# A change to a kernel

A Trainium2 kernel in raw Bass. Each change is traced through the code before it is run; then its result is given, and at the end why.

## The inputs

From the reference program:

~~~python
kernel_name = 'mk_gnn_ffn_d2_gnn_r32_20dd61'
~~~

The reference program's inputs, by name, type and shape:

~~~text
x: float32 [3125, 256]
src: int32 [53125]
dst: int32 [53125]
edge_attr_4: float32 [53125, 4]
edge_attr_8: float32 [53125, 8]
node_vec1: float32 [3125, 1]
L0_gnn_eps: float32 [1]
L0_gnn_W1: float32 [256, 512]
L0_gnn_b1: float32 [512]
L0_gnn_W2: float32 [512, 256]
L0_gnn_b2: float32 [256]
L0_gnn_gamma: float32 [256]
L0_gnn_beta: float32 [256]
L0_ffn_gate_w: float32 [256, 16]
L0_ffn_gate_b: float32 [16]
L0_ffn_w1: float32 [16, 256, 512]
L0_ffn_b1: float32 [16, 512]
L0_ffn_w2: float32 [16, 512, 256]
L0_ffn_b2: float32 [16, 256]
L0_ffn_gamma: float32 [256]
L0_ffn_beta: float32 [256]
L1_gnn_sc_w0: float32 [64, 64]
L1_gnn_sc_w1: float32 [64, 64]
L1_gnn_lin1_w0: float32 [64, 64]
L1_gnn_lin1_w1: float32 [64, 64]
L1_gnn_fc_w1: float32 [8, 64]
L1_gnn_fc_w2: float32 [64, 256]
L1_gnn_lin2_w00: float32 [64, 64]
L1_gnn_lin2_w01: float32 [64, 64]
L1_gnn_lin2_w10: float32 [64, 64]
L1_gnn_lin2_w11: float32 [64, 64]
L1_ffn_W1: float32 [256, 1024]
L1_ffn_b1: float32 [1024]
L1_ffn_Wg: float32 [1024, 8]
L1_ffn_bg: float32 [8]
L1_ffn_Wd: float32 [8, 1024, 256]
L1_ffn_bd: float32 [8, 256]
~~~

## The kernel

This version passes the check below. Parts that the changes do not touch are left out, as marked.

~~~python
from contextlib import ExitStack
import math
import concourse.bass as bass
from concourse import mybir
N, D = 3125, 256
E = 53125
P = 125
T = N // P
G = 5
NG = T // G
W = G * P
CUTS = [(0, 313), (313, W)]
# ... lines 13 to 15 left out
REC = 16
DST, SRC = 12, 13
EB = 256
NEB = (E + T * (EB - 1)) // EB
SLOTS = 8
NEB = -(-NEB // SLOTS) * SLOTS
TOK = 128
EPS = 1e-5
MAGIC = 12582912.0
VALS = 128 * 6 + 800
OFF = 128 * 6
MUL = 64
# ... lines 28 to 30 left out
F32, BF16, I32, U32 = mybir.dt.float32, mybir.dt.bfloat16, mybir.dt.int32, mybir.dt.uint32
ALU, ACT, AX = mybir.AluOpType, mybir.ActivationFunctionType, mybir.AxisListType
ds = bass.ds
GNN_B1, GNN_B2, GNN_GAMMA, GNN_BETA, FFN0_B1, FFN1_B1 = 0, 4, 6, 8, 10, 74
VEC_ROWS = 82
# ... lines 36 to 39 left out
    def __init__(self, nc, name):
        self.nc, self.name, self.ctx, self.taken = nc, name, ExitStack(), []
# ... lines 42 to 51 left out
    def sb(self, name, shape, dt=F32):
        return self.ctx.enter_context(self.nc.sbuf_tensor(f"{self.name}_{name}", shape, dt))
    def ps(self, name, shape, dt=F32):
        return self.ctx.enter_context(self.nc.psum_tensor(f"{self.name}_ps_{name}", shape, dt))
    def sem(self, name):
        self.taken.append(self.nc.alloc_semaphore(f"{self.name}_{name}"))
        return self.taken[-1]
    def sems(self, name, n):
        return [self.sem(f"{name}{j}") for j in range(n)]
def load_inputs(nc, k):
    with Phase(nc, "load") as ph:
        rows = ph.sb("rows", [VEC_ROWS, 128])
        iota_i = ph.sb("iota_i", [128, N], I32)
        ps_cols = ph.ps("cols", [128, 128])
        loaded, zeroed, made = ph.sem("loaded"), ph.sem("zeroed"), ph.sem("made")
        cols_ready, copied = ph.sem("cols_ready"), ph.sem("copied")
        block = ph.ctx.enter_context(nc.Block())
# ... lines 69 to 111 left out
        def _(pe):
            pe.wait_ge(loaded, count)
            pe.wait_ge(made, 6)
            pe.transpose(ps_cols[:, 0:VEC_ROWS], rows[:, :], k.ident[0:VEC_ROWS, 0:VEC_ROWS]).then_inc(cols_ready, 1)
        @block.vector
        def _(dve):
            dve.memset(k.eps5[:, :], EPS).then_inc(copied, 1)
            dve.wait_ge(cols_ready, 1)
            dve.tensor_copy(k.cols[:, :], ps_cols[:, 0:VEC_ROWS]).then_inc(copied, 1)
            dve.wait_ge(made, 6)
            dve.tensor_copy(k.iota[:, :], iota_i[:, :]).then_inc(copied, 1)
            dve.wait_ge(loaded, count)
            dve.tensor_scalar(k.eps[:, :], k.eps[:, :], 1.0, None, ALU.add).then_inc(copied, 1)
def pass_on(eng, gate):
    eng.sem_inc(gate, 1)
class RowNorm:
    def __init__(self, ph):
        self.stats, self.mv = ph.sb("ln_stats", [128, T, 6]), ph.sb("ln_mv", [128, T, 2])
        self.std, self.rstd = ph.sb("ln_std", [128, T]), ph.sb("ln_rstd", [128, T])
        self.stats_done, self.mv_done = ph.sem("ln_stats_done"), ph.sem("ln_mv_done")
        self.std_done, self.rstd_done = ph.sem("ln_std_done"), ph.sem("ln_rstd_done")
        self.out_done = ph.sem("ln_out_done")
# ... lines 134 to 151 left out
    def __init__(self, ph):
        self.stats, self.mv = ph.sb("ln_stats", [128, G, 6]), ph.sb("ln_mv", [128, G, 2])
        self.std, self.rstd = ph.sb("ln_std", [128, G]), ph.sb("ln_rstd", [128, G])
        self.stats_done, self.mv_done = ph.sem("ln_stats_done"), ph.sem("ln_mv_done")
        self.std_done, self.rstd_done = ph.sem("ln_std_done"), ph.sem("ln_rstd_done")
        self.out_done, self.gate = ph.sem("ln_out_done"), ph.sem("ln_gate")
def group_stats(dve, k, ln, i, first=False):
# ... lines 159 to 180 left out
        stored, gate = ph.sem("stored"), ph.sem("gate")
        block = ph.ctx.enter_context(nc.Block())
        @block.vector
        def _(dve):
            norm_stats(dve, k, ln)
            with dve.Fori(0, NG) as i:
                for j in range(G):
                    norm_tile(dve, k, ln, i * G + j, row(k.xn_sb, i * G + j))
        @block.scalar
        def _(act):
            norm_root(act, k, ln)
        @block.sync
        def _(sp):
            with sp.Fori(0, NG) as i:
                sp.wait_ge(ln.out_done, i * G + G)
                pass_on(sp, gate)
                sp.dma_start(k.xn_dram[ds(i * W, W), :].rearrange("(j p) d -> p j d", p=P), k.xn_sb[0:P, ds(i * G, G), :])\
                  .then_inc(stored, 16)
            sp.wait_ge(stored, 16 * NG)
def sort_edges(nc, k):
    with ExitStack() as held:
        def sb(name, shape, dt=F32):
            return held.enter_context(nc.sbuf_tensor(f"edges_{name}", shape, dt))
        e = Kept()
        e.rec = sb("rec", [128, EC, REC])
        e.onehot = sb("onehot", [128, ER, T, EG], BF16)
        e.cum = sb("cum", [128, ER + 1, T * EG], BF16)
        e.base = sb("base", [128, T * EG])
# ... lines 209 to 223 left out
        ps_base = ph.ps("base", [128, BG])
# ... lines 225 to 230 left out
        block = ph.ctx.enter_context(nc.Block())
        @block.sync
        def _(sp):
            sp.dma_start(dst_i[0:P, :], k.dst.rearrange("(p c) -> p c", p=P)).then_inc(dst_in, 16)
            sp.wait_ge(next_set, 1)
            last = (P - 1) * EC
            sp.dma_start(next_i[0:P - 1, :], k.dst[1:last + 1].rearrange("(p c) -> p c", c=EC)).then_inc(next_in, 16)
            sp.dma_start(next_i[P - 1:P, 0:EC - 1], k.dst[last + 1:E].rearrange("(p c) -> p c", p=1)).then_inc(next_in, 16)
        @block.scalar
        def _(act):
            act.dma_start(src_i[0:P, :], k.src.rearrange("(p c) -> p c", p=P)).then_inc(other_in, 16)
            act.dma_start(ea4[0:P, :, :], k.edge_attr_4.rearrange("(p c) w -> p c w", p=P)).then_inc(other_in, 16)
            act.dma_start(ea8[0:P, :, :], k.edge_attr_8.rearrange("(p c) w -> p c w", p=P)).then_inc(other_in, 16)
            act.wait_ge(other_in, 48)
            act.activation(e.rec[0:P, :, 0:8], ea8[0:P, :, :], ACT.Copy).then_inc(fields, 1)
            act.activation(e.rec[0:P, :, 8:12], ea4[0:P, :, :], ACT.Copy).then_inc(fields, 1)
        @block.gpsimd
        def _(pool):
            pool.memset(next_i[:, :], N).then_inc(next_set, 1)
            pool.memset(e.rec[0:P, :, SRC + 1:REC], 0.0).then_inc(fields, 1)
# ... lines 251 to 266 left out
            def chain(ins):
                done[0] += 1
                ins.then_inc(step, 1)
                dve.wait_ge(step, done[0])
# ... lines 271 to 300 left out
def place_edges(nc, k, e):
    BG = T * EG
    with Phase(nc, "place") as ph:
# ... lines 304 to 306 left out
        row_st, idx_st = ph.sb("row_st", [128, G, REC]), ph.sb("idx_st", [128, G], I32)
# ... lines 308 to 310 left out
        shift, dshift = ph.sb("shift", [128, T]), ph.sb("dshift", [128, T])
        NC = -(-NEB // 128)
        number, cmp = ph.sb("number", [128, NC]), ph.sb("cmp", [128, NC, T])
        blk_f, blk_s, blk_t = ph.sb("blk_f", [128, NC]), ph.sb("blk_s", [128, NC]), ph.sb("blk_t", [128, 2, NC])
        ps_number, ps_table = ph.ps("number", [128, NC]), ph.ps("table", [1, 2, NC * 128])
# ... lines 316 to 320 left out
        tail_made, stored, tail_stored, gate = ph.sem("tail_made"), ph.sem("stored"), ph.sem("tail_stored"), ph.sem("gate")
        block = ph.ctx.enter_context(nc.Block())
# ... lines 323 to 391 left out
            def chain(ins):
                done[0] += 1
                ins.then_inc(step, 1)
                dve.wait_ge(step, done[0])
# ... lines 396 to 426 left out
def row(buf, at, lo=0, hi=None, parts=P):
    return buf[0:parts, ds(at, 1), lo:hi].rearrange("p o d -> p (o d)")
# ... lines 429 to 433 left out
        got = [[ph.sb(f"got{s}{u}", [128, D]) for u in range(2)] for s in range(SLOTS)]
        onehot = [ph.sb(f"onehot{s}", [128, 2, P]) for s in range(SLOTS)]
        ps_sum = [ph.ps(f"sum{s}", [128, D]) for s in range(SLOTS)]
        rec_in, got_in = ph.sems("rec_in", SLOTS), ph.sems("got_in", SLOTS)
        summed, added = ph.sem("summed"), ph.sem("added")
        masked, gate = ph.sem("masked"), ph.sem("gate")
        block = ph.ctx.enter_context(nc.Block())
# ... lines 441 to 497 left out
def gin_mlp(nc, k):
    HID = 512
    HC = HID // 128
    with Phase(nc, "gin") as ph:
# ... lines 502 to 504 left out
        hid = ph.sb("hid", [128, HC, W])
        h2 = ph.sb("h2", [128, 2, NG, W])
        stats = ph.sb("stats", [128, 2, 2 * NG, 6])
        mv, std, rstd = ph.sb("mv", [128, 2, 2]), ph.sb("std", [128, 2]), ph.sb("rstd", [128, 2])
        scale, shift = ph.sb("scale", [128, 2]), ph.sb("shift", [128, 2])
        bn = ph.sb("bn", [128, G, 2, P])
        ps_t = [ph.ps(f"t{s}", [128, 2, 128]) for s in range(2)]
# ... lines 512 to 518 stand in the diff
        step, bn_std, bn_ready = ph.sem("step"), ph.sem("bn_std"), ph.sem("bn_ready")
        bn_made, bn_turned, x_made, gate = ph.sem("bn_made"), ph.sem("bn_turned"), ph.sem("x_made"), ph.sem("gate")
        block = ph.ctx.enter_context(nc.Block())
        @block.sync
# ... lines 523 to 538 stand in the diff
                for j in range(G):
                    if not first:
                        dve.wait_ge(turned, i * G + j - G + 1)
                        pass_on(dve, gate)
                    dve.scalar_tensor_tensor(h[0:P, j, :], row(k.xn_sb, i * G + j), k.eps[0:P, 0:1], row(k.agg, i * G + j, 0, D),
                                             ALU.mult, ALU.add).then_inc(h_made, 1)
            def statistics(i):
                for c, (a, b) in enumerate(CUTS):
                    for m in range(2):
                        dve.wait_ge(out_made, i * 4 + 2 * c + m + 1)
                        pass_on(dve, gate)
                        dve.bn_stats(stats[:, m, ds(i * 2 + c, 1), :].rearrange("p o w -> p (o w)"),
                                     h2[:, m, ds(i, 1), a:b].rearrange("p o w -> p (o w)")).then_inc(step, 1)
# ... lines 552 to 557 left out
            def chain(ins):
                done[0] += 1
                ins.then_inc(step, 1)
                dve.wait_ge(step, done[0])
# ... lines 562 to 668 left out
                transposes_back(i)
def expert_blocks(n, picks):
# ... lines 671 to 677 stand in the diff
        def sb(what, shape, dt=F32):
# ... lines 679 to 689 stand in the diff
    chunks = [(c, min(128, width - c)) for c in range(0, width, 128)]
    with Phase(nc, f"{m.name}_slots") as ph:
        totals = ph.sb("totals", [128, len(chunks)])
        totals_b = ph.sb("totals_b", [128, len(chunks), 128])
        base, rank = ph.sb("base", [128, n, cols]), ph.sb("rank", [128, n, cols])
        start_e, count_e = ph.sb("start_e", [128, n + 1]), ph.sb("count_e", [128, n])
        blk_n, blk_end = ph.sb("blk_n", [128, n]), ph.sb("blk_end", [128, 2, n])
# ... lines 697 to 702 stand in the diff
        tot_ready, totb_ready, base_ready, rank_ready = (ph.sem(f"{x}_ready") for x in ("tot", "totb", "base", "rank"))
        step = ph.sem("step")
        block = ph.ctx.enter_context(nc.Block())
        flat = m.onehot[:, :, :].rearrange("p e c -> p (e c)")
        @block.tensor
        def _(pe):
            for c, (at, w) in enumerate(chunks):
                last = pe.matmul(ps_tot[0:w, c:c + 1], flat[0:P, at:at + w], k.ones[0:P, 0:1], start=True, stop=True)
            last.then_inc(tot_ready, 1)
            for c, (a, b) in enumerate(cuts):
# ... lines 713 to 715 left out
            for c, (a, b) in enumerate(cuts):
                for q, (at, w) in enumerate(chunks):
# ... lines 718 to 723 stand in the diff
            def chain(ins):
# ... lines 725 to 730 stand in the diff
                dve.tensor_copy(totals_b[0:w, c, :], totals[0:w, c:c + 1].to_broadcast([w, 128])).then_inc(totb_ready, 1)
            dve.wait_ge(base_ready, 1)
            flat_base, flat_rank = (x[:, :, :].rearrange("p e c -> p (e c)") for x in (base, rank))
# ... lines 734 to 750 left out
            chain(dve.tensor_tensor(base[:, :, :], base[:, :, :], pad[:, :].unsqueeze(2).to_broadcast([128, n, cols]), ALU.add))
            dve.wait_ge(rank_ready, 1)
            for c, (a, b) in enumerate(cuts):
# ... lines 754 to 840 stand in the diff
        n_w1 = S if m.own_w1 else 1
        w1 = [ph.sb(f"w1_{s}", [128, 2, m.hid]) for s in range(n_w1)]
        w2 = [ph.sb(f"w2_{s}", [128, HC, D]) for s in range(S)]
        rows = [ph.sb(f"rows{s}", [128, D]) for s in range(S)]
        rows_t = [ph.sb(f"rows_t{b}", [128, 2, TOK]) for b in range(2)]
        hid = [ph.sb(f"hid{b}", [128, HC, TOK]) for b in range(2)]
        res = [ph.sb(f"res{s}", [128, D]) for s in range(S)]
# ... lines 848 to 850 left out
        ps_r = [ph.ps(f"r{b}", [128, D]) for b in range(2)]
        w1_in, w2_in, rows_in, stored = (ph.sems(x, S) for x in ("w1_in", "w2_in", "rows_in", "stored"))
        turned, kept, hid_sum, hid_made, res_sum, res_made = (
            ph.sem(x) for x in ("turned", "kept", "hid_sum", "hid_made", "res_sum", "res_made"))
        gate = ph.sem("gate")
        block = ph.ctx.enter_context(nc.Block())
        turns = m.blocks // S
        @block.sync
        def _(sp):
            if not m.own_w1:
                sp.dma_start(w1[0][:, :, :], w1_dram.rearrange("(c p) h -> p c h", p=128)).then_inc(w1_in[0], 16)
            def turn(i, first=False):
                for s in range(S):
                    n = i * S + s
                    e = sp.value_load(m.block_expert[0:1, ds(n, 1)], min_val=0, max_val=m.n - 1)
# ... lines 866 to 872 stand in the diff
                    sp.dma_start(w2[s][:, :, :], w2_dram[ds(e, 1), :, :].rearrange("o (c p) h -> p (o c) h", p=128))\
# ... lines 874 to 878 left out
        def _(pe):
            if not m.own_w1:
                pe.wait_ge(w1_in[0], 16)
            def landed(sems, i, s):
                pe.wait_ge(sems[s % S], i * 16 + (16 if s >= 0 else 0))
# ... lines 884 to 923 left out
        def _(act):
            def turn(i, first=False):
                for s in range(S):
# ... lines 927 to 930 left out
                    for c in range(HC):
# ... lines 932 to 934 left out
                        last = act.activation(hid[b][:, c, :], ps_h[b][c // 4][:, c % 4, :], function,
                                              bias=k.cols[:, ds(bias_row + c + e * HC, 1)] if m.own_w1 else
                                              k.cols[:, bias_row + c:bias_row + c + 1])
                    last.then_inc(hid_made, 1)
            turn(0, first=True)
            with act.Fori(1, turns) as i:
# ... lines 941 to 951 stand in the diff
                    dve.wait_ge(turned, n + 1)
                    dve.tensor_copy(rows_t[b][:, :, :], ps_t[b][:, :, :]).then_inc(kept, 1)
                    if not first or s >= 2:
                        finish(n - 2, i, s - 2, b, slot_used=not first and not (second and s < 2))
            turn(0, first=True)
            turn(1, second=True)
            with dve.Fori(2, turns) as i:
                turn(i)
            finish(m.blocks - 2, turns - 1, S - 2, 0)
# ... lines 961 to 972 stand in the diff
    wide = [P, T, n]
    chain(dve.tensor_reduce(best, logit, AX.X, ALU.max))
    chain(dve.tensor_tensor(score, logit, best.unsqueeze(2).to_broadcast(wide), ALU.is_equal))
    chain(dve.tensor_tensor(score, score, iota_down.unsqueeze(1).to_broadcast(wide), ALU.mult))
    chain(dve.tensor_reduce(place, score, AX.X, ALU.max))
# ... lines 978 to 983 stand in the diff
        gw = ph.sb("gw", [128, 2, m.n])
        xs, x_t = ph.sb("xs", [128, G, D]), ph.sb("x_t", [128, G, 2, P])
        logit, score = ph.sb("logit", [128, T, m.n]), ph.sb("score", [128, T, m.n])
        first, rest, down = ph.sb("first", [128, T, m.n]), ph.sb("rest", [128, T, m.n]), ph.sb("down", [128, m.n])
        best, place = ph.sb("best", [128, 2, T]), ph.sb("place", [128, T])
        diff, ratio, den = ph.sb("diff", [128, T]), ph.sb("ratio", [128, T]), ph.sb("den", [128, T])
        ps_t = [ph.ps(f"t{s}", [128, 2, 128]) for s in range(4)]
# ... lines 991 to 1001 stand in the diff
                group_rstd(dve, ln, i)
                for j in range(G):
                    if not first_turn:
                        dve.wait_ge(turned, i * G + j - G + 1)
                        dve.wait_ge(spread, i * G + j - G + 1)
# ... lines 1007 to 1011 left out
            def logits(i):
                dve.wait_ge(logit_sum, i * G + G)
                dve.tensor_tensor(logit[0:P, ds(i * G, G), :], ps_l[0:P, :, :],
                                  k.gate_b[0:P, :].unsqueeze(1).to_broadcast([P, G, m.n]), ALU.add).then_inc(logit_made, 1)
# ... lines 1016 to 1022 left out
            def chain(ins):
                done[0] += 1
                ins.then_inc(step, 1)
                dve.wait_ge(step, done[0])
# ... lines 1027 to 1061 left out
        def _(pe):
# ... lines 1063 to 1071 left out
            def transposes(i, first_turn=False):
                for j in range(G):
# ... lines 1074 to 1080 left out
                    last.then_inc(turned, 1)
            transposes(0, first_turn=True)
            logits(0, first_turn=True)
# ... lines 1084 to 1201 stand in the diff
def edge_table(nc, k):
    with Phase(nc, "table") as ph:
# ... lines 1204 to 1212 left out
        apart, turned, kept, made, y_made, added = (ph.sem(x) for x in ("apart", "turned", "kept", "made", "y_made", "added"))
        stored, gate = ph.sem("stored"), ph.sem("gate")
        block = ph.ctx.enter_context(nc.Block())
        @block.gpsimd
        def _(pool):
            pool.memset(raw[:, :, :, :], 0.0).then_inc(raw_zero, 1)
# ... lines 1219 to 1336 left out
        got = [ph.sb(f"got{s}", [128, 2, 4, MUL]) for s in range(SLOTS)]
        onehot = [ph.sb(f"onehot{b}", [128, 2, P]) for b in range(2)]
        onehot_ea0 = [ph.sb(f"onehot_ea0{b}", [128, 2, P]) for b in range(2)]
        attr_t = [ph.sb(f"attr_t{b}", [2 * REC, 128]) for b in range(2)]
        hid = [ph.sb(f"hid{b}", [128, 128]) for b in range(2)]
# ... lines 1342 to 1348 left out
        rec_in, got_in = ph.sems("rec_in", SLOTS), ph.sems("got_in", SLOTS)
# ... lines 1350 to 1353 left out
        fc1_zero, cleared, gate = ph.sem("fc1_zero"), ph.sem("cleared"), ph.sem("gate")
        block = ph.ctx.enter_context(nc.Block())
        turns = NEB // SLOTS
# ... lines 1357 to 1520 left out
        raw_zero, raw_in, w_made, staged, turned, kept, made, added, gate = (
            ph.sem(x) for x in ("raw_zero", "raw_in", "w_made", "staged", "turned", "kept", "made", "added", "gate"))
        block = ph.ctx.enter_context(nc.Block())
        @block.sync
        def _(sp):
            w00, w01, w10, w11 = k.L1_gnn_lin2_w00, k.L1_gnn_lin2_w01, k.L1_gnn_lin2_w10, k.L1_gnn_lin2_w11
            sp.wait_ge(raw_zero, 1)
            for q, (wa, wb) in enumerate([(w00, w11), (w11, w11), (w01, w10), (w10, w10)]):
                sp.dma_start(raw[0:MUL, q, 0:MUL], wa).then_inc(raw_in, 16)
                sp.dma_start(raw[MUL:128, q, MUL:128], wb).then_inc(raw_in, 16)
# ... lines 1531 to 1540 left out
            def add(i, j):
                dve.wait_ge(made, i * G + j + 1)
                pass_on(dve, gate)
                x, a = row(k.x_sb, i * G + j), k.node_a[0:P, ds(i * G + j, 1)]
                dve.scalar_tensor_tensor(x[:, 0:MUL], ps_o[j % 4][0:P, 0:MUL], a, x[:, 0:MUL], ALU.mult, ALU.add).then_inc(added, 1)
                dve.scalar_tensor_tensor(vectors_apart(x), ps_o[j % 4][0:P, MUL:D].rearrange("p (c u) -> p c u", c=3), a,
                                         vectors_apart(x), ALU.mult, ALU.add).then_inc(added, 1)
# ... lines 1548 to 1604 left out
def route_second(nc, k, m):
    HC = m.hid // 128
    with Phase(nc, "route1") as ph:
        ln = GroupNorm(ph)
        w1, wg = ph.sb("w1", [128, 2, m.hid]), ph.sb("wg", [128, HC, m.n])
        xs, x_t, hid = ph.sb("xs", [128, G, D]), ph.sb("x_t", [128, 2, W]), ph.sb("hid", [128, HC, W])
        logit, score, picked = (ph.sb(x, [128, T, m.n]) for x in ("logit", "score", "picked"))
        shifted, expd, down = ph.sb("shifted", [128, T, m.n]), ph.sb("expd", [128, T, m.n]), ph.sb("down", [128, m.n])
        best, place, total = ph.sb("best", [128, T]), ph.sb("place", [128, T]), ph.sb("total", [128, T])
# ... lines 1614 to 1616 left out
        ps_l = [ph.ps(f"l{c}", [128, 512]) for c in range(2)]
        w_in, turned, kept, hid_sum, hid_made, logit_sum, logit_made = (
# ... lines 1619 to 1630 stand in the diff
                for c, (a, b) in enumerate(CUTS):
                    dve.wait_ge(logit_sum, 2 * i + c + 1)
                    dve.tensor_copy(logit_t[:, ds(i * W + a, b - a)], ps_l[c][0:m.n, 0:b - a]).then_inc(logit_made, 1)
            def group(i, first_turn=False, last=False):
                group_rstd(dve, ln, i)
                for j in range(G):
                    if not first_turn:
                        dve.wait_ge(turned, i * G + j - G + 1)
                        dve.wait_ge(spread, i * G + j - G + 1)
# ... lines 1640 to 1651 left out
            def chain(ins):
                done[0] += 1
                ins.then_inc(step, 1)
                dve.wait_ge(step, done[0])
# ... lines 1656 to 1737 left out
def build(nc, inputs, out, stop=99):
# ... lines 1739 to 1744 left out
     k.L1_ffn_bd) = inputs
    Phase.spent.clear()
    with ExitStack() as ctx:
        def sb(name, shape, dt=F32):
            return ctx.enter_context(nc.sbuf_tensor(name, shape, dt))
        k.x_sb = sb("x_sb", [128, T, D])
        k.xn_sb = sb("xn_sb", [128, T, D])
        k.ident = sb("ident", [128, 128])
# ... lines 1753 to 1755 left out
        k.onesf = sb("onesf", [128, 128])
        k.iota = sb("iota", [128, N])
        k.cols = sb("cols", [128, VEC_ROWS])
# ... lines 1759 to 1761 left out
        k.beta = sb("beta", [128, D])
# ... lines 1763 to 1766 left out
        k.block_tile = sb("block_tile", [128, NEB], I32)
        def dram(name, shape, dt=F32):
# ... lines 1769 to 1775 stand in the diff
        first_norm(nc, k)
        sort_edges(nc, k)
        with nc.sbuf_tensor("agg0", [128, T, D], F32) as k.agg:
            sum_neighbours(nc, k)
            gin_mlp(nc, k)
# ... lines 1781 to 1792 stand in the diff
        edge_table(nc, k)
        with nc.sbuf_tensor("agg1", [128, T, 2 * D], F32) as k.agg:
            sum_messages(nc, k)
            update_nodes(nc, k)
# ... lines 1797 to 1806 stand in the diff
    import numpy as _np
# ... lines 1808 to 1820 left out
~~~

## The check

Each version is built for the chip and then run in the instruction-level simulator with its race detector on. The run must end, and the outputs must be finite and agree with the reference within bounds. A version can fail by a data race, a semaphore race, a deadlock, NaN or inf, wrong values, a read of memory that it has not written, or a refusal by the build. The simulator fills memory that was never written with NaN and refuses most reads of bytes that still belong to an earlier tile.

## Change 1, to the kernel above

~~~diff
--- before.py
+++ after.py
@@ -512,7 +512,6 @@
         ps_h = [ph.ps(f"h{s}", [128, 512]) for s in range(4)]
         ps_o = [ph.ps(f"o{s}", [128, 512]) for s in range(2)]
         back = ps_h
-        zeros, zero_made, zero_stored = ph.sb("zeros", [128, 4, D]), ph.sem("zero_made"), ph.sem("zero_stored")
         w_in = ph.sem("w_in")
         h_made, turned, kept = ph.sem("h_made"), ph.sem("turned"), ph.sem("kept")
         hid_sum, hid_made, out_sum, out_made = ph.sem("hid_sum"), ph.sem("hid_made"), ph.sem("out_sum"), ph.sem("out_made")
@@ -523,16 +522,6 @@
         def _(sp):
             sp.dma_start(w1[:, :, :], k.L0_gnn_W1.rearrange("(c p) h -> p c h", p=128)).then_inc(w_in, 16)
             sp.dma_start(w2[:, :, :], k.L0_gnn_W2.rearrange("(c p) h -> p c h", p=128)).then_inc(w_in, 16)
-            sp.wait_ge(zero_made, 1)
-            stores = 0
-            for rows in (k.rows0, k.rows1):
-                for at in range(0, rows.shape[0], 4 * TOK):
-                    sp.dma_start(rows[at:at + 4 * TOK, :].rearrange("(p c) d -> p c d", c=4), zeros[:, :, :]).then_inc(zero_stored, 16)
-                    stores += 16
-            sp.wait_ge(zero_stored, stores)
-        @block.gpsimd
-        def _(pool):
-            pool.memset(zeros[:, :, :], 0.0).then_inc(zero_made, 1)
         @block.vector
         def _(dve):
             def start_rows(i, first=False):
@@ -671,7 +660,7 @@
     blocks = (N * picks + n * (TOK - 1)) // TOK
     return blocks + -blocks % 4
 class Experts:
-    def __init__(self, nc, ctx, name, rows, n, picks, hid, own_w1):
+    def __init__(self, nc, ctx, name, n, picks, hid, own_w1):
         self.name, self.n, self.picks, self.hid, self.own_w1 = name, n, picks, hid, own_w1
         self.cols = T * picks
         self.blocks = expert_blocks(n, picks)
@@ -679,11 +668,12 @@
             return ctx.enter_context(nc.sbuf_tensor(f"{name}_{what}", shape, dt))
         self.onehot = sb("onehot", [128, n, self.cols], BF16)
         self.prob = sb("prob", [128, self.cols])
-        self.slot_i = sb("slot_i", [128, self.cols], I32)
+        self.token = sb("token", [128, self.blocks], I32)
+        self.place = sb("place", [128, self.blocks], I32)
+        self.bias = sb("bias", [128, n, D])
         self.block_expert = sb("block_expert", [128, self.blocks], I32)
-        self.rows = rows
-        self.results = nc.dram_tensor(f"{name}_results", [self.blocks * TOK, D], F32, kind="Internal").ap()
-def pick_slots(nc, k, m):
+        self.results = nc.dram_tensor(f"{name}_results", [picks * N + self.blocks * TOK, D], F32, kind="Internal").ap()
+def pick_slots(nc, k, m, bias_dram):
     n, cols = m.n, m.cols
     width = n * cols
     cuts = [(a, min(a + 400, width)) for a in range(0, width, 400)]
@@ -697,6 +687,16 @@
         pad = ph.sb("pad", [128, n])
         cmp, blk_f = ph.sb("cmp", [128, m.blocks, n]), ph.sb("blk_f", [128, m.blocks])
         slot_f = ph.sb("slot_f", [128, cols])
+        lane, home = ph.sb("lane", [128, cols]), ph.sb("home", [128, cols])
+        number = ph.sb("number", [128, cols])
+        TB = 8
+        by_lane = [ph.sb(f"by_lane{b}", [128, TOK]) for b in range(TB)]
+        by_home = ph.sb("by_home", [128, cols, m.blocks])
+        token_f, late, empty, spare = (ph.sb(x, [128, m.blocks]) for x in ("token_f", "late", "empty", "spare"))
+        ps_token = ph.ps("token", [128, m.blocks])
+        ps_lane = ph.ps("lane", [128, 1])
+        lane_col, lane_made, lane_col_made = ph.sb("lane_col", [128, 1]), ph.sem("lane_made"), ph.sem("lane_col_made")
+        by_lane_made, by_home_made, placed, bias_in = ph.sem("by_lane_made"), ph.sem("by_home_made"), ph.sem("placed"), ph.sem("bias_in")
         ps_tot = ph.ps("tot", [128, len(chunks)])
         ps_base = [ph.ps(f"base{c}", [128, 400]) for c in range(len(cuts))]
         ps_rank = [ph.ps(f"rank{c}", [128, 400]) for c in range(len(cuts))]
@@ -718,6 +718,17 @@
                     last = pe.matmul(ps_base[c][:, 0:b - a], totals_b[0:w, q, :], k.below[0:w, OFF - at + a:OFF - at + b],
                                      start=(q == 0), stop=(q == len(chunks) - 1))
             last.then_inc(base_ready, 1)
+            pe.matmul(ps_lane[:, :], k.iota[0:1, 0:128], k.onesf[0:1, 0:1], start=True, stop=True).then_inc(lane_made, 1)
+            pe.wait_ge(by_home_made, 1)
+            for c in range(cols):
+                pe.wait_ge(by_lane_made, c + 1)
+                pe.matmul(ps_token[:, :], by_lane[c % TB][0:P, :], by_home[0:P, c, :], start=(c == 0), stop=(c == cols - 1))\
+                  .then_inc(placed, 1)
+        @block.sync
+        def _(sp):
+            for e in range(n):
+                sp.dma_start(m.bias[:, e, :], bias_dram[e:e + 1, :].rearrange("o d -> (o d)").partition_broadcast(128)).then_inc(bias_in, 16)
+            sp.wait_ge(bias_in, 16 * n)
         @block.vector
         def _(dve):
             done = [0]
@@ -725,6 +736,13 @@
                 done[0] += 1
                 ins.then_inc(step, 1)
                 dve.wait_ge(step, done[0])
+            dve.wait_ge(lane_made, 1)
+            dve.tensor_copy(lane_col[:, :], ps_lane[:, :]).then_inc(lane_col_made, 1)
+            dve.wait_ge(lane_col_made, 1)
+            planes = number[0:P, :].rearrange("p (t q) -> p q t", q=m.picks)
+            for q in range(m.picks):
+                chain(dve.tensor_scalar(planes[:, q, :], k.iota[0:P, 0:T], float(P), float(q * N + 1), ALU.mult, ALU.add))
+            chain(dve.tensor_scalar(number[0:P, :], number[0:P, :], lane_col[0:P, :], None, ALU.add))
             dve.wait_ge(tot_ready, 1)
             for c, (at, w) in enumerate(chunks):
                 chain(dve.tensor_copy(totals[0:w, c:c + 1], ps_tot[0:w, c:c + 1]))
@@ -754,87 +772,33 @@
                 chain(dve.tensor_tensor(flat_rank[0:P, a:b], ps_rank[c][0:P, 0:b - a], flat_base[0:P, a:b], ALU.add))
             chain(dve.tensor_tensor(flat_rank[0:P, :], flat_rank[0:P, :], flat[0:P, :], ALU.mult))
             chain(dve.tensor_reduce(slot_f[0:P, :], rank[0:P, :, :].rearrange("p e c -> p c e"), AX.X, ALU.add))
-            chain(dve.tensor_copy(m.slot_i[0:P, :], slot_f[0:P, :]))
+            chain(dve.tensor_scalar(home[0:P, :], slot_f[0:P, :], 1.0 / TOK, 0.5 / TOK - 0.5, ALU.mult, ALU.add))
+            chain(dve.tensor_scalar(home[0:P, :], home[0:P, :], MAGIC, None, ALU.add))
+            chain(dve.tensor_scalar(home[0:P, :], home[0:P, :], MAGIC, None, ALU.subtract))
+            chain(dve.scalar_tensor_tensor(lane[0:P, :], home[0:P, :], float(-TOK), slot_f[0:P, :], ALU.mult, ALU.add))
+            dve.tensor_tensor(by_home[0:P, :, :], k.iota[0:P, 0:m.blocks].unsqueeze(1).to_broadcast([P, cols, m.blocks]),
+                              home[0:P, :].unsqueeze(2).to_broadcast([P, cols, m.blocks]), ALU.is_equal).then_inc(by_home_made, 1)
+            for c in range(cols):
+                if c >= TB:
+                    dve.wait_ge(placed, c - TB + 1)
+                dve.tensor_scalar(by_lane[c % TB][0:P, :], k.iota[0:P, 0:TOK], lane[0:P, c:c + 1], number[0:P, c:c + 1],
+                                  ALU.is_equal, ALU.mult).then_inc(by_lane_made, 1)
             chain(dve.tensor_tensor(cmp[:, :, :], k.iota[:, 0:m.blocks].unsqueeze(2).to_broadcast([128, m.blocks, n]),
                                     end.unsqueeze(1).to_broadcast([128, m.blocks, n]), ALU.is_ge))
             chain(dve.tensor_reduce(blk_f[:, :], cmp[:, :, :], AX.X, ALU.add))
             chain(dve.tensor_scalar(blk_f[:, :], blk_f[:, :], float(n - 1), None, ALU.min))
             chain(dve.tensor_copy(m.block_expert[:, :], blk_f[:, :]))
-def send_rows(nc, k, m, bias_dram, base, target, beta=None):
-    K = m.picks
-    with Phase(nc, f"{m.name}_send") as ph:
-        bias = ph.sb("bias", [m.n, D])
-        mix, mix_w = ph.sb("mix", [128, G, m.n, K]), ph.sb("mix_w", [128, G, m.n])
-        mix_t = ph.sb("mix_t", [m.n, G, P])
-        ps_m = [ph.ps(f"m{b}", [128, 128]) for b in range(2)]
-        ps_b = [ph.ps(f"b{j}", [128, D]) for j in range(G)]
-        gate, bias_in, sent = ph.sem("gate"), ph.sem("bias_in"), ph.sem("sent")
-        mix_made, mixed, mix_turned, mix_kept, bias_sum, based = (
-            ph.sem(x) for x in ("mix_made", "mixed", "mix_turned", "mix_kept", "bias_sum", "based"))
-        block = ph.ctx.enter_context(nc.Block())
-        @block.sync
-        def _(sp):
-            sp.dma_start(bias[:, :], bias_dram).then_inc(bias_in, 16)
-        @block.vector
-        def _(dve):
-            def add_biases(i):
-                for j in range(G):
-                    dve.wait_ge(bias_sum, i * G + j + 1)
-                    pass_on(dve, gate)
-                    dve.tensor_tensor(row(target, i * G + j), ps_b[j][0:P, :], row(base, i * G + j), ALU.add).then_inc(based, 1)
-            def turn(i, first=False):
-                if not first:
-                    dve.wait_ge(mix_turned, i * G)
-                for j in range(G):
-                    cols = ds((i * G + j) * K, K)
-                    dve.tensor_tensor(mix[0:P, j, :, :], m.onehot[0:P, :, cols],
-                                      m.prob[0:P, cols].unsqueeze(1).to_broadcast([P, m.n, K]), ALU.mult).then_inc(mix_made, 1)
-                dve.wait_ge(mix_made, i * G + G)
-                pass_on(dve, gate)
-                for j in range(G):
-                    dve.tensor_reduce(mix_w[0:P, j, :], mix[0:P, j, :, :], AX.X, ALU.add).then_inc(mixed, 1)
-                if beta is not None:
-                    group = k.x_sb[0:P, ds(i * G, G), :]
-                    dve.tensor_tensor(group, group, beta[0:P, :].unsqueeze(1).to_broadcast([P, G, D]), ALU.add)
-                if not first:
-                    add_biases(i - 1)
-            turn(0, first=True)
-            with dve.Fori(1, NG) as i:
-                turn(i)
-            add_biases(NG - 1)
-        @block.scalar
-        def _(act):
-            with act.Fori(0, NG) as i:
-                for j in range(G):
-                    act.wait_ge(mix_turned, i * G + j + 1)
-                    pass_on(act, gate)
-                    act.activation(mix_t[:, j, :], ps_m[j % 2][0:m.n, 0:P], ACT.Copy).then_inc(mix_kept, 1)
-        @block.tensor
-        def _(pe):
-            pe.wait_ge(bias_in, 16)
-            def tiles(i, first=False):
-                for j in range(G):
-                    pe.wait_ge(mixed, i * G + j + 1)
-                    if not first or j >= 2:
-                        pe.wait_ge(mix_kept, i * G + (j - 1 if j else 0))
-                    pe.transpose(ps_m[j % 2][0:m.n, 0:P], mix_w[0:P, j, :], k.ident[0:P, 0:P]).then_inc(mix_turned, 1)
-                for j in range(G):
-                    pe.wait_ge(mix_kept, i * G + j + 1)
-                    if not first:
-                        pe.wait_ge(based, i * G + j - G + 1)
-                    pe.matmul(ps_b[j][0:P, :], mix_t[:, j, :], bias[:, :], start=True, stop=True).then_inc(bias_sum, 1)
-            tiles(0, first=True)
-            with pe.Fori(1, NG) as i:
-                tiles(i)
-        @block.gpsimd
-        def _(pool):
-            for t in range(T):
-                for q in range(K):
-                    pool.indirect_dma_start(
-                        m.rows, bass.IndirectOffsetOnAxis(ap=m.slot_i[0:P, t * K + q:t * K + q + 1].bitcast(U32), axis=0),
-                        k.xn_sb[0:P, t, :], None).then_inc(sent, 16)
-            pool.wait_ge(sent, T * K * 16)
-def run_experts(nc, k, m, w1_dram, w2_dram, bias_row, function):
+            dve.wait_ge(placed, cols)
+            chain(dve.tensor_copy(token_f[:, :], ps_token[:, :]))
+            chain(dve.tensor_scalar(empty[:, :], token_f[:, :], 0.0, None, ALU.is_equal))
+            chain(dve.tensor_scalar(late[:, :], token_f[:, :], float(N), float(-N), ALU.is_gt, ALU.mult))
+            chain(dve.scalar_tensor_tensor(late[:, :], token_f[:, :], -1.0, late[:, :], ALU.add, ALU.add))
+            chain(dve.tensor_scalar(m.token[:, :], late[:, :], 0.0, None, ALU.max))
+            chain(dve.tensor_scalar(spare[:, :], k.iota[:, 0:m.blocks], float(TOK), float(m.picks * N + 1), ALU.mult, ALU.add))
+            chain(dve.tensor_scalar(spare[:, :], spare[:, :], lane_col[:, :], None, ALU.add))
+            chain(dve.tensor_tensor(spare[:, :], spare[:, :], empty[:, :], ALU.mult))
+            chain(dve.scalar_tensor_tensor(m.place[:, :], token_f[:, :], -1.0, spare[:, :], ALU.add, ALU.add))
+def run_experts(nc, k, m, w1_dram, w2_dram, bias_row, function, beta=None):
     HC = m.hid // 128
     S = 4
     with Phase(nc, f"{m.name}_run") as ph:
@@ -866,7 +830,6 @@
                     if not first:
                         sp.wait_ge(res_sum, n - S + 1)
                         pass_on(sp, gate)
-                    sp.dma_start(rows[s][:, :], m.rows[ds(n * TOK, TOK), :]).then_inc(rows_in[s], 16)
                     if m.own_w1:
                         sp.dma_start(w1[s][:, :, :], w1_dram[ds(e, 1), :, :].rearrange("o (c p) h -> p (o c) h", p=128))\
                           .then_inc(w1_in[s], 16)
@@ -941,11 +904,14 @@
                 turn(i)
         @block.vector
         def _(dve):
+            if beta is not None:
+                dve.tensor_tensor(k.x_sb[0:P, :, :], k.x_sb[0:P, :, :], beta[0:P, :].unsqueeze(1).to_broadcast([P, T, D]), ALU.add)
             def finish(n, i, s, b, slot_used=True):
+                e = dve.value_load(m.block_expert[0:1, ds(n, 1)], min_val=0, max_val=m.n - 1)
                 dve.wait_ge(res_sum, n + 1)
                 if slot_used:
                     dve.wait_ge(stored[s % S], i * 16 - (16 if s < 0 else 0))
-                dve.tensor_copy(res[s % S][:, :], ps_r[b][:, :]).then_inc(res_made, 1)
+                dve.tensor_tensor(res[s % S][:, :], ps_r[b][:, :], row(m.bias, e, parts=128), ALU.add).then_inc(res_made, 1)
             def turn(i, first=False, second=False):
                 for s in range(S):
                     n, b = i * S + s, s % 2
@@ -961,12 +927,21 @@
             finish(m.blocks - 1, turns - 1, S - 1, 1)
         @block.gpsimd
         def _(pool):
-            with pool.Fori(0, turns) as i:
-                for s in range(S):
-                    n = i * S + s
-                    pool.wait_ge(res_made, n + 1)
-                    pass_on(pool, gate)
-                    pool.dma_start(m.results[ds(n * TOK, TOK), :], res[s][:, :]).then_inc(stored[s], 16)
+            def fetch(n):
+                if n >= S:
+                    pool.wait_ge(turned, n - S + 1)
+                pool.indirect_dma_start(rows[n % S][:, :], None, k.xn_dram,
+                                        bass.IndirectOffsetOnAxis(ap=m.token[:, n:n + 1].bitcast(U32), axis=0)).then_inc(rows_in[n % S], 16)
+            def send(n):
+                pool.wait_ge(res_made, n + 1)
+                pool.indirect_dma_start(m.results, bass.IndirectOffsetOnAxis(ap=m.place[:, n:n + 1].bitcast(U32), axis=0),
+                                        res[n % S][:, :], None).then_inc(stored[n % S], 16)
+            for n in range(m.blocks):
+                fetch(n)
+                if n >= S:
+                    send(n - S)
+            for n in range(m.blocks - S, m.blocks):
+                send(n)
             for s in range(S):
                 pool.wait_ge(stored[s], 16 * turns)
 def best_of(dve, chain, logit, best, score, place, onehot, n, iota_down):
@@ -978,6 +953,12 @@
     chain(dve.tensor_tensor(onehot, iota_down.unsqueeze(1).to_broadcast(wide), place.unsqueeze(2).to_broadcast(wide), ALU.is_equal))
 def make_iota_down(dve, chain, k, down, n):
     chain(dve.tensor_scalar(down, k.iota[0:P, 0:n], -1.0, float(n), ALU.mult, ALU.add))
+def store_rows(sp, k, spread, stored, gate):
+    with sp.Fori(0, NG) as i:
+        sp.wait_ge(spread, i * G + G)
+        pass_on(sp, gate)
+        sp.dma_start(k.xn_dram[ds(i * W, W), :].rearrange("(j p) d -> p j d", p=P), k.xn_sb[0:P, ds(i * G, G), :]).then_inc(stored, 16)
+    sp.wait_ge(stored, 16 * NG)
 def route_first(nc, k, m):
     with Phase(nc, "route0") as ph:
         ln = GroupNorm(ph)
@@ -991,11 +972,12 @@
         ps_l = ph.ps("l", [128, G, m.n])
         w_in, turned, kept, logit_sum, logit_made = (ph.sem(x) for x in ("w_in", "turned", "kept", "logit_sum", "logit_made"))
         spread, step, diff_made, ratio_made = ph.sem("spread"), ph.sem("step"), ph.sem("diff_made"), ph.sem("ratio_made")
-        gate = ph.sem("gate")
+        gate, stored = ph.sem("gate"), ph.sem("stored")
         block = ph.ctx.enter_context(nc.Block())
         @block.sync
         def _(sp):
             sp.dma_start(gw[:, :, :], k.L0_ffn_gate_w.rearrange("(c p) e -> p c e", p=128)).then_inc(w_in, 16)
+            store_rows(sp, k, spread, stored, gate)
         @block.vector
         def _(dve):
             def group(i, first_turn=False, last=False):
@@ -1084,118 +1066,93 @@
             with pe.Fori(1, NG) as i:
                 transposes(i)
                 logits(i)
-def gather_results(pool, m, i, idx_made, idx_st, got, got_in, gate):
-    for j in range(G):
-        pool.wait_ge(idx_made, i * G + j + 1)
-        pass_on(pool, gate)
-        for q in range(m.picks):
-            pool.indirect_dma_start(got[0:P, j, q, :], None, m.results,
-                                    bass.IndirectOffsetOnAxis(ap=idx_st[0:P, j, q:q + 1].bitcast(U32), axis=0))\
-                .then_inc(got_in[j], 16)
 def combine_first(nc, k, m):
     K = m.picks
     with Phase(nc, f"{m.name}_combine") as ph:
-        idx_st, got = ph.sb("idx_st", [128, G, K], I32), ph.sb("got", [128, G, K, D])
+        got = [ph.sb(f"got{s}", [128, K, G, D]) for s in range(NG)]
+        z = ph.sb("z", [128, 2, G, D])
         stats, mv = ph.sb("stats", [128, G, 6]), ph.sb("mv", [128, G, 2])
         std, rstd, shift = ph.sb("std", [128, G]), ph.sb("rstd", [128, G]), ph.sb("shift", [128, G])
         zn = ph.sb("zn", [128, G, D])
-        got_in = ph.sems("got_in", G)
-        idx_made, z_made, stats_done, mv_done, std_done, rstd_done, shift_done, zn_made, scaled, gate = (
-            ph.sem(x) for x in ("idx_made", "z_made", "stats_done", "mv_done", "std_done", "rstd_done", "shift_done", "zn_made",
-                                "scaled", "gate"))
+        got_in = ph.sems("got_in", NG)
+        z_made, stats_done, mv_done, std_done, rstd_done, shift_done, zn_made, scaled, gate = (
+            ph.sem(x) for x in ("z_made", "stats_done", "mv_done", "std_done", "rstd_done", "shift_done", "zn_made", "scaled", "gate"))
         block = ph.ctx.enter_context(nc.Block())
-        @block.gpsimd
-        def _(pool):
-            with pool.Fori(0, NG) as i:
-                gather_results(pool, m, i, idx_made, idx_st, got, got_in, gate)
+        @block.sync
+        def _(sp):
+            for i in range(NG):
+                for q in range(K):
+                    sp.dma_start(got[i][0:P, q, :, :], m.results[i * W + q * N:i * W + q * N + W, :].rearrange("(j p) d -> p j d", p=P))\
+                      .then_inc(got_in[i], 16)
         @block.vector
         def _(dve):
-            def indices(i, j):
-                dve.tensor_copy(idx_st[0:P, j, :], m.slot_i[0:P, ds((i * G + j) * K, K)]).then_inc(idx_made, 1)
             def finish(i):
-                group = k.x_sb[0:P, ds(i * G, G), :]
+                group = k.x_sb[0:P, i * G:i * G + G, :]
                 dve.wait_ge(zn_made, i * G + G)
                 dve.tensor_tensor(zn[0:P, :, :], zn[0:P, :, :], k.gamma[0:P, :].unsqueeze(1).to_broadcast([P, G, D]), ALU.mult)\
                    .then_inc(scaled, 1)
                 dve.wait_ge(scaled, i * 2 + 1)
                 dve.tensor_tensor(group, zn[0:P, :, :], group, ALU.add).then_inc(scaled, 1)
-            def turn(i, first=False, last=False):
-                for j in range(G):
-                    z = row(k.z, i * G + j)
-                    dve.wait_ge(got_in[j], (i + 1) * 16 * K)
-                    for q in range(K):
-                        ins = dve.scalar_tensor_tensor(z, got[0:P, j, q, :], m.prob[0:P, ds((i * G + j) * K + q, 1)], z, ALU.mult, ALU.add)
-                        ins.then_inc(z_made, 1)
-                        dve.wait_ge(z_made, (i * G + j) * K + q + 1)
-                    if not last:
-                        indices(i + 1, j)
-                    dve.bn_stats(stats[0:P, j, :], z).then_inc(stats_done, 1)
-                if not first:
+            for i in range(NG):
+                dve.wait_ge(got_in[i], 16 * K)
+                if i >= 2:
+                    dve.wait_ge(zn_made, i * G - G)
+                for q in range(K):
+                    for j in range(G):
+                        zj = z[0:P, i % 2, j, :]
+                        t = i * G + j
+                        if q:
+                            dve.wait_ge(z_made, (i * K + q - 1) * G + j + 1)
+                        dve.scalar_tensor_tensor(zj, got[i][0:P, q, j, :], m.prob[0:P, t * K + q:t * K + q + 1],
+                                                 zj if q else k.xn_sb[0:P, t, :], ALU.mult, ALU.add).then_inc(z_made, 1)
+                dve.wait_ge(z_made, (i + 1) * K * G)
+                for j in range(G):
+                    dve.bn_stats(stats[0:P, j, :], z[0:P, i % 2, j, :]).then_inc(stats_done, 1)
+                if i:
                     finish(i - 1)
                 dve.wait_ge(stats_done, i * G + G)
-                pass_on(dve, gate)
                 for j in range(G):
                     dve.bn_aggr(mv[0:P, j, :], stats[0:P, j, :]).then_inc(mv_done, 1)
                 dve.wait_ge(std_done, i + 1)
                 dve.reciprocal(rstd[0:P, :], std[0:P, :]).then_inc(rstd_done, 1)
                 dve.wait_ge(rstd_done, i + 1)
                 dve.scalar_tensor_tensor(shift[0:P, :], mv[0:P, :, 0], -1.0, rstd[0:P, :], ALU.mult, ALU.mult).then_inc(shift_done, 1)
-            for j in range(G):
-                indices(0, j)
-            turn(0, first=True)
-            with dve.Fori(1, NG - 1) as i:
-                turn(i)
-            turn(NG - 1, last=True)
             finish(NG - 1)
         @block.scalar
         def _(act):
-            def turn(i, first=False):
+            for i in range(NG):
                 act.wait_ge(mv_done, i * G + G)
                 act.activation(std[0:P, :], mv[0:P, :, 1], ACT.Sqrt, bias=k.eps5[0:P, 0:1]).then_inc(std_done, 1)
                 act.wait_ge(shift_done, i + 1)
-                if not first:
+                if i:
                     act.wait_ge(scaled, i * 2)
-                pass_on(act, gate)
-                for j in range(G):
-                    act.activation(zn[0:P, j, :], row(k.z, i * G + j), ACT.Identity, bias=shift[0:P, j:j + 1],
+                for j in range(G):
+                    act.activation(zn[0:P, j, :], z[0:P, i % 2, j, :], ACT.Identity, bias=shift[0:P, j:j + 1],
                                    scale=rstd[0:P, j:j + 1]).then_inc(zn_made, 1)
-            turn(0, first=True)
-            with act.Fori(1, NG) as i:
-                turn(i)
 def combine_second(nc, k, m):
     with Phase(nc, f"{m.name}_combine") as ph:
-        idx_st, got = ph.sb("idx_st", [128, G, 1], I32), ph.sb("got", [128, G, 1, D])
-        got_in = ph.sems("got_in", G)
-        idx_made, x_made, stored, gate = (ph.sem(x) for x in ("idx_made", "x_made", "stored", "gate"))
+        got = [ph.sb(f"got{s}", [128, G, D]) for s in range(NG)]
+        got_in = ph.sems("got_in", NG)
+        x_made, stored = ph.sem("x_made"), ph.sem("stored")
         block = ph.ctx.enter_context(nc.Block())
-        @block.gpsimd
-        def _(pool):
-            with pool.Fori(0, NG) as i:
-                gather_results(pool, m, i, idx_made, idx_st, got, got_in, gate)
+        @block.scalar
+        def _(act):
+            for i in range(NG):
+                act.dma_start(got[i][0:P, :, :], m.results[i * W:i * W + W, :].rearrange("(j p) d -> p j d", p=P))\
+                   .then_inc(got_in[i], 16)
         @block.vector
         def _(dve):
-            def indices(i, j):
-                dve.tensor_copy(idx_st[0:P, j, :], m.slot_i[0:P, ds(i * G + j, 1)]).then_inc(idx_made, 1)
-            def add(i, j):
-                x = row(k.x_sb, i * G + j)
-                dve.wait_ge(got_in[j], (i + 1) * 16)
-                dve.scalar_tensor_tensor(x, got[0:P, j, 0, :], m.prob[0:P, ds(i * G + j, 1)], x, ALU.mult, ALU.add).then_inc(x_made, 1)
-                dve.wait_ge(x_made, i * G + j + 1)
-            for j in range(G):
-                indices(0, j)
-            with dve.Fori(0, NG - 1) as i:
-                for j in range(G):
-                    add(i, j)
-                    pass_on(dve, gate)
-                    indices(i + 1, j)
-            for j in range(G):
-                add(NG - 1, j)
+            for i in range(NG):
+                dve.wait_ge(got_in[i], 16)
+                for j in range(G):
+                    t = i * G + j
+                    dve.scalar_tensor_tensor(k.x_sb[0:P, t, :], got[i][0:P, j, :], m.prob[0:P, t:t + 1], k.x_sb[0:P, t, :],
+                                             ALU.mult, ALU.add).then_inc(x_made, 1)
         @block.sync
         def _(sp):
-            with sp.Fori(0, NG) as i:
+            for i in range(NG):
                 sp.wait_ge(x_made, i * G + G)
-                pass_on(sp, gate)
-                sp.dma_start(k.out[ds(i * W, W), :].rearrange("(j p) d -> p j d", p=P), k.x_sb[0:P, ds(i * G, G), :]).then_inc(stored, 16)
+                sp.dma_start(k.out[i * W:i * W + W, :].rearrange("(j p) d -> p j d", p=P), k.x_sb[0:P, i * G:i * G + G, :]).then_inc(stored, 16)
             sp.wait_ge(stored, 16 * NG)
 def vectors_apart(ap):
     return ap[:, MUL:D].rearrange("p (u c) -> p c u", c=3)
@@ -1619,12 +1576,14 @@
             ph.sem(x) for x in ("w_in", "turned", "kept", "hid_sum", "hid_made", "logit_sum", "logit_made"))
         logits_back = ph.sem("logits_back")
         spread, step, shift_made, exp_made, gate = (ph.sem(x) for x in ("spread", "step", "shift_made", "exp_made", "gate"))
+        stored = ph.sem("stored")
         block = ph.ctx.enter_context(nc.Block())
         H2 = 2 * HC
         @block.sync
         def _(sp):
             sp.dma_start(w1[:, :, :], k.L1_ffn_W1.rearrange("(c p) h -> p c h", p=128)).then_inc(w_in, 16)
             sp.dma_start(wg[:, :, :], k.L1_ffn_Wg.rearrange("(c p) h -> p c h", p=128)).then_inc(w_in, 16)
+            store_rows(sp, k, spread, stored, gate)
         @block.vector
         def _(dve):
             def logits(i):
@@ -1769,7 +1728,6 @@
             return nc.dram_tensor(name, shape, dt, kind="Internal").ap()
         k.xn_dram = dram("xn_dram", [N, D])
         k.recs = dram("recs", [E + EB, REC])
-        k.rows0, k.rows1 = dram("ffn0_rows", [expert_blocks(16, 2) * TOK, D]), dram("ffn1_rows", [expert_blocks(8, 1) * TOK, D])
         k.out = out
         k.y_dram = dram("y_dram", [N, D])
         load_inputs(nc, k)
@@ -1781,12 +1739,10 @@
         if stop <= 1:
             return
         with ExitStack() as held:
-            m = Experts(nc, held, "ffn0", k.rows0, 16, 2, 512, True)
+            m = Experts(nc, held, "ffn0", 16, 2, 512, True)
             route_first(nc, k, m)
-            pick_slots(nc, k, m)
-            k.z = held.enter_context(nc.sbuf_tensor("z", [128, T, D], F32))
-            send_rows(nc, k, m, k.L0_ffn_b2, k.xn_sb, k.z, k.beta)
-            run_experts(nc, k, m, k.L0_ffn_w1, k.L0_ffn_w2, FFN0_B1, ACT.Relu)
+            pick_slots(nc, k, m, k.L0_ffn_b2)
+            run_experts(nc, k, m, k.L0_ffn_w1, k.L0_ffn_w2, FFN0_B1, ACT.Relu, k.beta)
             combine_first(nc, k, m)
         if stop <= 2:
             return
@@ -1797,10 +1753,9 @@
         if stop <= 3:
             return
         with ExitStack() as held:
-            m = Experts(nc, held, "ffn1", k.rows1, 8, 1, 1024, False)
+            m = Experts(nc, held, "ffn1", 8, 1, 1024, False)
             route_second(nc, k, m)
-            pick_slots(nc, k, m)
-            send_rows(nc, k, m, k.L1_ffn_bd, k.x_sb, k.x_sb)
+            pick_slots(nc, k, m, k.L1_ffn_bd)
             run_experts(nc, k, m, k.L1_ffn_W1, k.L1_ffn_Wd, FFN1_B1, ACT.Gelu)
             combine_second(nc, k, m)
 def kernel(**inputs):
~~~

### Trace

1. The diff, hunk by hunk.
- `gin_mlp`: drops `zeros`, `zero_made`, `zero_stored`, the SP stores into `k.rows0`/`k.rows1`, and the Pool memset.
- `Experts`: drops `rows` and `slot_i`; adds `token`, `place`, `bias [128, n, D]`; `results` grows to `picks*N + blocks*TOK` rows.
- `pick_slots` buffers: `lane`, `home`, `number`, eight `by_lane`, `by_home`, `token_f`, `late`, `empty`, `spare`, `lane_col`; PSUM `ps_token`, `ps_lane`; semaphores `lane_made`, `lane_col_made`, `by_lane_made`, `by_home_made`, `placed`, `bias_in`.
- `pick_slots` PE: one matmul into `ps_lane` and `cols` matmuls into `ps_token`, after the base matmuls. A new SP block loads the bias.
- `pick_slots` DVE: a lane copy and `number` before the totals; home, lane and one-hots after the rank; then `token` and `place`.
- `send_rows`: removed.
- `run_experts`: SP no longer loads rows; DVE adds beta and the bias; Pool gathers by `token` and scatters by `place`.
- Routes: `store_rows` on SP and a `stored` semaphore.
- Combines: gathers become static plain DMAs, with `z` double-buffered.
- `build`: drops the `rows` tensors, `k.z` and `send_rows`.

2. The removed zeroing. The waits `sp.wait_ge(zero_made, 1)` and `sp.wait_ge(zero_stored, stores)` go together with the memset and the stores. The readers of `m.rows` were the SP load in `run_experts` and the `send_rows` scatter, and both are removed. Nothing is left waiting in `gin_mlp`, so this closes.

3. Sizes for ffn0: `cols = 25*2 = 50` and `width = 16*50 = 800`. There are two cuts and seven chunks (six of 128 and one of 32). `blocks = (6250 + 16*127)//128 = 8282//128 = 64`, already a multiple of 4. Declared PSUM is token, lane, tot, base0, base1, rank0, rank1: seven tensors, each within 2 KiB, so at most eight banks even at one bank each. `by_home` is 50*64*4 = 12800 bytes per partition. The largest combine buffer is five `got` of 10240 bytes. No SBUF total can be formed from the printed lines.

4. Operands of the lane matmul: `pe.matmul(ps_lane[:, :], k.iota[0:1, 0:128], k.onesf[0:1, 0:1], start=True, stop=True)`. K = 1, M = 128, N = 1, fp32 from SBUF into PSUM. It turns the row 0..127 into a column, provided `k.onesf` holds ones. Legal for the engine.

5. Order of the PE queue in `pick_slots`, from top to bottom:
(a) seven matmuls into `ps_tot`, then `last.then_inc(tot_ready, 1)`;
(b) a loop over cuts whose body and following lines are left out;
(c) matmuls into `ps_base` reading `totals_b[0:w, q, :]`, then `last.then_inc(base_ready, 1)`;
(d) new: the `ps_lane` matmul `.then_inc(lane_made, 1)`;
(e) new: `pe.wait_ge(by_home_made, 1)` and the token loop.
The only increment of `lane_made` is (d). The Trainium skill's TensorE page says matmuls start and complete in program order; only LDWEIGHTS is pulled ahead. So (d) cannot take effect before (c).

6. Order of the DVE queue: the first instruction is `dve.wait_ge(lane_made, 1)`. The copy to `lane_col`, its own wait, the two chained `number` planes and the lane add follow. Only then come `dve.wait_ge(tot_ready, 1)`, the seven copies into `totals`, and `dve.tensor_copy(totals_b[0:w, c, :], ...).then_inc(totb_ready, 1)`. VectorE's queue is FIFO, so no `totals_b` write starts before `lane_made` is 1.

7. Does (c) wait for `totals_b`? `totals_b` is written only by DVE, with `then_inc(totb_ready, 1)` each time, and PE is its only printed reader, in (c). The wait itself would stand in the three omitted lines between the loop headers. The kernel before the change passes with the race detector on, so PE's read of `totals_b` must be ordered after the DVE writes. The semaphore attached to those writes, `totb_ready`, has no printed wait elsewhere in the function. The omitted PE lines are untouched by the diff. The dependency therefore holds: (c) needs bytes that DVE produces.

8. Values at the standstill. PE issues (a), `tot_ready` = 1; the rank matmuls can run if they sit in (b). Then PE stops for `totb_ready`, which is 0 and should reach 7. DVE is at `lane_made >= 1` with value 0. SP has loaded the bias, `bias_in` = 256, and is done. Could another engine raise `lane_made` or `totb_ready`? SP's new block raises only `bias_in`, and no other block of this phase is printed. The cycle is: PE (c) waits for DVE's `totals_b`; DVE waits for PE (d); (d) is behind (c). It closes on the first pass in ffn0 and does not depend on timing.

9. Could the omitted PE lines leave (c) unordered instead? Then (c) would read `totals_b` before it is written, which the preceding passing version excludes. This alternative does not stand.

10. The rest of `pick_slots`. The `by_lane` slot c % 8 is rewritten at c = 8 after `placed >= 1`, at c = 49 after `placed >= 42`; PE frees slot 1 (c = 41) with `placed` = 42. Good. PE waits `by_home_made` once and `by_lane_made >= c + 1`, with the DVE increments in the same order. `dve.wait_ge(placed, cols)` precedes the read of `ps_token`. No second cycle.

11. The indices. An empty place has `token_f` 0: `token` = max(-1, 0) = 0, and `place` = -1 + 6250 + 1 + 128*m + lane, at most 6250 + 8191, inside 6250 + 8192 rows. A token of number v > 3125 gives v - 1 - 3125. Both stay in bounds and unique.

12. `run_experts`, Pool. `fetch(4)` waits `turned >= 1`, which frees rows[0]; `send(0)` waits `res_made >= 1`. DVE reaches `finish(0)` in its trip for block 2, whose rows are already fetched. At the end, `fetch(63)` waits `turned >= 60`, then `send(59)`, then 60 to 63. Each `stored[s]` ends at 16*16. The printed waits show no cycle here.

13. Combine: for i = 4, q = 1 the rows are 2500 + 3125 to 6250, in range. `z` slot 0 at i = 2 waits `zn_made >= 5`, the five tiles of group 0. That closes.

14. Weighing. The printed tail phases and indices hold. The one finding is the PE/DVE cycle in `pick_slots`, met in ffn0 on every schedule: `dve.wait_ge(lane_made, 1)` stands ahead of the `totals_b` writes, and its increment stands behind the matmuls that consume `totals_b`. A build refusal over space is not indicated. The forecast is a deadlock.

Verdict before the run: it deadlocks (chance of passing: 3 in 100).

### Result

The version deadlocked.

~~~text
DeadlockException: Deadlock detected!
simulate(): machine quiescent with 44 timeline(s) still parked — deadlock:
  core 0 I-3303: parked on SemWait { wait: SyncWait { sync_type: semaphore, id: 124, ant_name: Some("ffn0_slots_totb_ready"), wait_mode: sem_ge_imm, wait_value: Some(7), wait_reg: None }, receive_overhead_ns: 29 }
  core 0 I-3441: parked on SemWait { wait: SyncWait { sync_type: semaphore, id: 117, ant_name: Some("ffn0_slots_lane_made"), wait_mode: sem_ge_imm, wait_value: Some(1), wait_reg: None }, receive_overhead_ns: 7 }
[cut]
~~~

## Trying a fix

Step 8 found it: I-3303 is PE parked on `ffn0_slots_totb_ready` >= 7; I-3441 is DVE parked on `ffn0_slots_lane_made` >= 1. The rest is cut. The `ps_lane` matmul must precede PE's wait for `totals_b`; behind `tot_ready`, its inputs are already available.

~~~diff
--- before.py
+++ after.py
@@ -710,4 +710,5 @@
                 last = pe.matmul(ps_tot[0:w, c:c + 1], flat[0:P, at:at + w], k.ones[0:P, 0:1], start=True, stop=True)
             last.then_inc(tot_ready, 1)
+            pe.matmul(ps_lane[:, :], k.iota[0:1, 0:128], k.onesf[0:1, 0:1], start=True, stop=True).then_inc(lane_made, 1)
             for c, (a, b) in enumerate(cuts):
                 last = pe.matmul(ps_rank[c][0:P, 0:b - a], k.tri[0:P, 0:P], flat[0:P, a:b], start=True, stop=True)
@@ -719,5 +720,4 @@
                                      start=(q == 0), stop=(q == len(chunks) - 1))
             last.then_inc(base_ready, 1)
-            pe.matmul(ps_lane[:, :], k.iota[0:1, 0:128], k.onesf[0:1, 0:1], start=True, stop=True).then_inc(lane_made, 1)
             pe.wait_ge(by_home_made, 1)
             for c in range(cols):
~~~

The matmul reads only `k.iota` and `k.onesf`, made in an earlier phase, so `lane_made` rises without DVE. DVE then fills `totals_b`, and `totb_ready` reaches 7. Every count and buffer size stays as it was, and `ps_lane` has one writer. What remains is a fault the deadlock hid: the order of `spread` against the stores to `k.xn_dram`, or the indexed transfers and bias reads in `run_experts`. The printed waits for these look sound, so a pass is likely. Chance of passing: 84 in 100.

The patched version passed the check.

The pass confirms that the cycle is gone and that no second fault lay behind it in the simulator; the patched version was not run on a chip. The patch cures the fault and keeps the whole change: the same matmul, only moved. That `k.onesf` is made in an earlier phase, as the forecast states, rests on left-out lines. The order between `ps_tot` and `ps_lane` is free. No other printed place needs mending.

## Why change 1 failed

The deciding rule comes from the code: an engine's instructions run behind its own waits, so a wait must not stand ahead of the increment of a second dependency that runs the other way while its own increment stands behind that dependency's wait. The Trainium skill's TensorE page agrees: VectorE is strict FIFO, and matmuls start in program order. Before the change, DVE reached its `totals_b` copies with only `tot_ready` to wait for from another engine. A chip would hang too, since nothing else raises either semaphore; not run.

The trace in hindsight. The forecast before the run was right. Step 8 decided it, with steps 5 and 6 giving the two queue orders. Two side remarks are false, and neither touches the verdict. Step 2 lists the `send_rows` scatter among the readers of `m.rows`, but it wrote them; the only reader was the SP load in `run_experts`. Step 11 calls both indices unique: `place` is, but `token` repeats, since every empty place gets 0 and in ffn0 each token is picked twice. `token` only drives a gather, so repeats do no harm. Steps 7 and 9 rested on left-out PE lines and inferred the `totb_ready` wait from the data flow; the message confirms that wait and its value. Recounted and correct: 64 blocks, 50 columns, 12800 bytes for `by_home`, `placed >= 42` at c = 49, last place 6250 + 8191, and `turned >= 60` for `fetch(63)`. The pass of the patched version settles in the simulator the doubts about the index bounds and the Pool order in `run_experts`.

To carry over. When a change puts a wait at the head of one engine's block, find the instruction that raises it on the other engine, and check that nothing queued ahead of that instruction waits for work behind the new wait.
